# A change to a kernel

A Trainium2 kernel in raw Bass. Each change is traced through the code before it is run; then its result is given, and at the end why.

## The inputs

From the reference program:

~~~python
kernel_name = 'mk_macaron_d1_jaxref_r8_10ee32'
_drawn_inputs = setup_inputs
def setup_inputs(seed: int=0):
    np.random.seed(seed)
    _w = jnp.asarray
    def _L0_attn_setup():
        import jax, jax.numpy as jnp
        import numpy as np
        HEADS = 16
        DIM_HEAD = 64
        B, T, C = (4, 256, 128)
        def apply_rope(x):
            d = x.shape[-1]
            seq_len = x.shape[1]
            inv_freq = 1.0 / 10000.0 ** (jnp.arange(0, d, 2, dtype=jnp.float32) / d)
            pos = jnp.arange(seq_len, dtype=jnp.float32)
            ang = pos[:, None] * inv_freq[None, :]
            sin = jnp.sin(ang)[None]
            cos = jnp.cos(ang)[None]
            x1, x2 = (x[..., 0::2], x[..., 1::2])
            rot = jnp.stack([x1 * cos - x2 * sin, x1 * sin + x2 * cos], axis=-1)
            return rot.reshape(x.shape)
        key = jax.random.key(seed)
        ks = jax.random.split(key, 6)
        inner = HEADS * DIM_HEAD
        w = 0.02
        return {'x': jax.random.normal(ks[0], (B, T, C), dtype=jnp.float32), 'Wq': jax.random.normal(ks[1], (C, inner), dtype=jnp.float32) * w, 'Wk': jax.random.normal(ks[2], (C, inner), dtype=jnp.float32) * w, 'Wv': jax.random.normal(ks[3], (C, inner), dtype=jnp.float32) * w, 'Wo': jax.random.normal(ks[4], (inner, C), dtype=jnp.float32) * w, 'bo': jnp.zeros((C,), dtype=jnp.float32)}
    _L0_attn_in = _L0_attn_setup()
    def _L0_ffn_setup():
        import jax, jax.numpy as jnp
        import numpy as np
        B, S, D = (4, 256, 128)
        E, F = (8, 512)
        key = jax.random.key(seed)
        ks = jax.random.split(key, 5)
        x = jax.random.normal(ks[0], (B, S, D), dtype=jnp.float32)
        switch_w = jax.random.normal(ks[1], (D, E), dtype=jnp.float32) * D ** (-0.5)
        switch_b = jnp.zeros((E,), dtype=jnp.float32)
        w1 = jax.random.normal(ks[2], (E, D, F), dtype=jnp.float32) * D ** (-0.5)
        b1 = jnp.zeros((E, F), dtype=jnp.float32)
        w2 = jax.random.normal(ks[3], (E, F, D), dtype=jnp.float32) * F ** (-0.5)
        b2 = jnp.zeros((E, D), dtype=jnp.float32)
        return {'x': x, 'switch_w': switch_w, 'switch_b': switch_b, 'w1': w1, 'b1': b1, 'w2': w2, 'b2': b2}
    _L0_ffn_in = _L0_ffn_setup()
    _d = {'L0_attn_x': _L0_attn_in['x'], 'L0_attn_Wq': _L0_attn_in['Wq'], 'L0_attn_Wk': _L0_attn_in['Wk'], 'L0_attn_Wv': _L0_attn_in['Wv'], 'L0_attn_Wo': _L0_attn_in['Wo'], 'L0_attn_bo': _L0_attn_in['bo'], 'L0_ffn_switch_w': _L0_ffn_in['switch_w'], 'L0_ffn_switch_b': _L0_ffn_in['switch_b'], 'L0_ffn_w1': _L0_ffn_in['w1'], 'L0_ffn_b1': _L0_ffn_in['b1'], 'L0_ffn_w2': _L0_ffn_in['w2'], 'L0_ffn_b2': _L0_ffn_in['b2']}
    _x0 = _d['L0_attn_x']
    _d['L0_attn_x'] = jax.random.normal(jax.random.fold_in(jax.random.key(seed), 1), (8, 512, 128), dtype=_x0.dtype)
    del _x0
    return _d
def setup_inputs(seed=0):
    import zlib
    import numpy as np
    out = dict(_drawn_inputs(seed))
    spreads = {'L0_attn_bo': (0.0, 0.1),
     'L0_ffn_switch_b': (0.0, 0.1),
     'L0_ffn_b1': (0.0, 0.297),
     'L0_ffn_b2': (0.0, 0.1)}
    factors = {'L0_attn_Wq': 8.0, 'L0_attn_Wk': 8.0, 'L0_attn_Wv': 3.143, 'L0_attn_Wo': 2.935}
    for name, (base, spread) in spreads.items():
        noise = np.random.default_rng([zlib.crc32(name.encode()), seed]).standard_normal(out[name].shape)
        drawn = base * np.exp(spread * noise) if base else spread * noise
        out[name] = jnp.asarray(drawn.astype(out[name].dtype))
    for name, factor in factors.items():
        out[name] = (out[name] * factor).astype(out[name].dtype)
    return out
~~~

## The kernel

This version passes the check below. Parts that the changes do not touch are left out, as marked.

~~~python
from contextlib import ExitStack
import numpy as np
import concourse.bass as bass
from concourse import mybir
B, T, D = 8, 512, 128
TILE = 128
NJ = T // TILE
N = B * T
HEADS, DH = 16, 64
PAIRS = HEADS // 2
EX, F = 8, 512
FC = F // 128
# ... lines 13 to 17 left out
XN, XX, GATE, TOK, ROW = 0, D, 2 * D, 2 * D + 1, 2 * D + 2
NOWHERE = 1 << 20
NPL = B
NRAW = 4
# ... lines 22 to 25 left out
SUPER = [[(3, 0, 4)], [(0, 0, 1), (2, 128, 3)], [(1, 0, 2)]]
NG = 2 * len(SUPER)
def macaron_kernel(nc, x, wq, wk, wv, wo, bo, sw, sb_, w1, b1, w2, b2,
                   c_ident, c_mask, c_upper, c_rope, c_small, c_slots, out):
    f32, f32r, bf16, i32 = mybir.dt.float32, mybir.dt.float32r, mybir.dt.bfloat16, mybir.dt.int32
    ALU, ACT, AX = mybir.AluOpType, mybir.ActivationFunctionType, mybir.AxisListType
    ds = bass.ds
    ctx = ExitStack()
    with ctx:
        def sb(name, shape, dt=f32):
            return ctx.enter_context(nc.sbuf_tensor(name, shape, dt))
        def sem(name):
            return ctx.enter_context(nc.semaphore(name))
        region = nc.dram_tensor("routed_rows", [ROWS, ROW], f32).ap()
        x1 = nc.dram_tensor("x_after_ffn1", [N, D], f32).ap()
# ... lines 41 to 47 left out
        small = sb("small", [128, 2, NJ, EX])
# ... lines 49 to 60 left out
        raw = [sb(f"raw{i}", [128, 512]) for i in range(NRAW)]
        bias_hl = sb("bias_hl", [128, 2, 40], f32r)
        bias_raw = sb("bias_raw", [128, 40])
        PL = [sb(f"payload{i}", [128, NJ, ROW]) for i in range(NPL)]
# ... lines 65 to 67 left out
        var = sb("var", [128, B, NJ])
        rstd = sb("rstd", [128, B, NJ])
        mhalf = sb("mhalf", [128, B, NJ])
        xT = sb("xT", [128, T])
# ... lines 72 to 77 left out
        first = sb("first", [128, NJ])
# ... lines 79 to 83 left out
        rk = sb("rk", [128, NJ, EX])
        posf = sb("posf", [128, NJ])
        pos = [sb(f"pos{i}", [128, NJ], i32) for i in range(NPL)]
        cnt = sb("cnt", [1, EX])
        tiles_e = sb("tiles_e", [1, EX])
        tri = sb("tri", [1, EX, EX])
        ends = sb("ends", [1, EX])
        skip = sb("skip", [1, EX])
        sl_e = sb("sl_e", [1, SLOTS])
        sl_r = sb("sl_r", [1, SLOTS])
# ... lines 94 to 118 stand in the diff
        GT = [PT[0][:, :], PT[1][:, :], cosq[:, :], sink[:, :]]
# ... lines 120 to 125 stand in the diff
        prep, bias_hi, bias_in, bias_ld, bf_ld, w2_ld = [sem(n) for n in (
            "prep", "bias_high", "biases_loaded", "bias_rows", "bf16_consts_loaded", "w2_loaded")]
# ... lines 128 to 135 stand in the diff
            "xT", "xsplit", "hidden", "gelu", "hiddenT", "hiddenT_out", "y", "out")]
        l_var, l_rstd, l_xn, l_t, l_hi, l_lo = [sem("ln_" + n) for n in (
# ... lines 138 to 145 stand in the diff
            if not isinstance(v, int) or v > 0:
                e.wait_ge(s, v)
        def wait_here(e, s, v):
            wait(e, s, v)
            e.sem_inc(tick, 1)
# ... lines 151 to 154 left out
        for w, dst, k in ((wq, wqk, 0), (wk, wqk, 2), (wv, wvs, 0)):
# ... lines 156 to 159 left out
        def xrows(src, b):
            return src.rearrange("(b j p) d -> b p j d", p=TILE, j=NJ)[ds(b, 1)].rearrange("o p j d -> p (o j) d")
        for_router, for_attention = (r_var, r_rstd, r_xn), (l_var, l_rstd, l_xn)
        def pool_rstd(e, m, use, at=0, to=1):
            e.wait_ge(use[0], m + 1)
            nc.gpsimd.tensor_tensor(rstd[:, at:to, :], var[:, at:to, :], mhalf[:, at:to, :], ALU.pow).then_inc(use[1], 1)
        def dve_stats(par, at=0):
# ... lines 167 to 171 left out
        def dve_var(use, at=0, to=1):
            nc.vector.drain()
            nc.vector.tensor_scalar(var[:, at:to, :], mv[:, at:to, :, 1], EPS, None, ALU.add).then_inc(use[0], 1)
        def dve_norm(e, m, par, use, at=0):
            wait(e, use[1], m + 1)
            for j in range(NJ):
                last = nc.vector.tensor_scalar(PL[par][:, j, XN:XN + D], PL[par][:, j, XX:XX + D],
                                               mv[:, at, j, 0:1], rstd[:, at, j:j + 1], ALU.subtract, ALU.mult)
            last.then_inc(use[2], 1)
        def pe_norm_T(par, bankT, done):
            for j in range(NJ):
                last = nc.tensor.transpose(bankT[:, 128 * j:128 * j + 128], PL[par][:, j, XN:XN + D], ident[:, :])
            last.then_inc(done, 1)
# ... lines 185 to 188 left out
        def pe_logits(e, n, bankL):
            e.wait_ge(r_xt, n + 1)
            for j in range(NJ):
                last = nc.tensor.matmul(bankL[:, EX * j:EX * j + EX], xT[:, 128 * j:128 * j + 128], swt[:, :],
                                        start=True, stop=True)
            last.then_inc(r_lg, 1)
        def dve_route(e, n, bankL):
            V_ = nc.vector
            e.wait_ge(r_lg, n + 1)
            V_.tensor_tensor(lg[:, :, :], bankL[:, 0:NJ * EX].rearrange("p (j e) -> p j e", j=NJ), sbias[:, :, :], ALU.add)
            V_.drain()
            V_.tensor_reduce(lmax[:, :], lg[:, :, :], AX.X, ALU.max)
            V_.drain()
            top = lmax[:, :].unsqueeze(2).broadcast_to([128, NJ, EX])
            V_.tensor_tensor(ldiff[:, :, :], lg[:, :, :], top, ALU.subtract).then_inc(r_d, 1)
            V_.tensor_tensor(eq[:, :, :], lg[:, :, :], top, ALU.is_equal)
            V_.drain()
            V_.tensor_tensor(eq[:, :, :], eq[:, :, :], small[:, 0], ALU.mult)
            V_.drain()
            V_.tensor_reduce(first[:, :], eq[:, :, :], AX.X, ALU.max)
            V_.drain()
            V_.tensor_tensor(oh[:, :, :], small[:, 0], first[:, :].unsqueeze(2).broadcast_to([128, NJ, EX]), ALU.is_equal)
            V_.drain()
            V_.tensor_copy(ohb[:, :, :], oh[:, :, :])
            V_.tensor_copy(cumb[:, :], cum[:, :]).then_inc(r_oh, 1)
        def act_exp(e, n):
            e.wait_ge(r_d, n + 1)
            nc.scalar.activation(lexp[:, :, :], ldiff[:, :, :], ACT.Exp).then_inc(r_ex, 1)
        def pe_rank(e, n, bankR):
            e.wait_ge(r_oh, n + 1)
            R = bankR[:, 0:NJ * EX]
            nc.tensor.matmul(R, onesb[:, :], cumb[:, :].unsqueeze(1).broadcast_to([128, NJ, EX]), start=True, stop=False)
            for j in range(NJ - 1):
                nc.tensor.matmul(bankR[:, EX * (j + 1):NJ * EX], onesb[:, :],
                                 ohb[:, j:j + 1, :].broadcast_to([128, NJ - 1 - j, EX]), start=False, stop=False)
            nc.tensor.matmul(R, upperb[:, :], ohb[:, :, :], start=False, stop=True).then_inc(r_rk, 1)
# ... lines 225 to 232 stand in the diff
            V_.tensor_tensor(cum[:, :], cum[:, :], ohsum[:, :], ALU.add)
            V_.drain()
            V_.tensor_reduce(posf[:, :], rk[:, :, :], AX.X, ALU.add)
            e.wait_ge(r_ex, n + 1)
            V_.tensor_reduce(lsum[:, :], lexp[:, :, :], AX.X, ALU.add)
            V_.drain()
            V_.reciprocal(lsum[:, :], lsum[:, :])
            V_.tensor_copy(PL[par][:, :, TOK:TOK + 1].bitcast(i32).rearrange("p j o -> p (j o)"), tokens[:, ds(b * NJ, NJ)])
            V_.drain()
            V_.tensor_scalar(PL[par][:, :, GATE], lsum[:, :], 0.5, None, ALU.mult)
            V_.tensor_copy(pos[par][:, :], posf[:, :]).then_inc(r_pos, 1)
        def pool_scatter(e, n, par):
            wait_here(e, r_pos, n + 1)
            for j in range(NJ):
                nc.gpsimd.indirect_dma_start(region, bass.IndirectOffsetOnAxis(ap=pos[par][:, j:j + 1], axis=0),
                                             PL[par][:, j, :], None).then_inc(r_sc[par], 16)
        def pe_counts(e, k):
            e.wait_ge(r_cnt, 2 * k + 1)
            nc.tensor.matmul(bY[:, 0:EX], onesb[:, :], cumb[:, :], start=True, stop=True).then_inc(r_cnt, 1)
        def dve_table(e, k):
# ... lines 253 to 258 left out
            V_.tensor_copy(cumb[:, :], cum[:, :]).then_inc(r_cnt, 1)
            e.wait_ge(r_cnt, 2 * k + 2)
# ... lines 261 to 265 left out
            V_.tensor_copy(pad_row[:, :], skip[:, :]).then_inc(r_prow, 1)
# ... lines 267 to 316 left out
        def experts_pe(e, k):
# ... lines 318 to 331 left out
            def hidden_T(j, s):
                e.wait_ge(e_g, J + j + 1)
                wait(e, e_ge, J + j - 1)
                for c in range(FC):
                    last = nc.tensor.transpose(bT[s % 2][:, 128 * c:128 * c + 128], G[s % 4][:, 128 * c:128 * c + 128],
# ... lines 337 to 363 left out
        def experts_dve(e, k):
# ... lines 365 to 371 left out
            def last(j, s):
# ... lines 373 to 376 left out
                nc.vector.scalar_tensor_tensor(OUT[s % 4], bY[:, 0:D], XS[s][:, GATE:GATE + 1], XS[s][:, XX:XX + D],
                                               ALU.mult, ALU.add).then_inc(e_o, 1)
# ... lines 379 to 385 left out
        def experts_act(e, k, high=None):
            J = k * SLOTS
            def step(j, s):
                if high and isinstance(j, int) and 1 <= j <= NCH - EX:
                    high(EX + j - 1)
                if tile_at(j):
                    e.wait_ge(e_h, J + j + 1)
                    wait(e, e_gt, J + j - 3)
                    nc.scalar.activation(G[s % 4], bS[s % 2][:, :], ACT.Gelu_apprx_tanh).then_inc(e_g, 1)
                if tile_at(j - 1):
                    t = (s - 1) % RING
                    e.wait_ge(e_gt, J + j)
                    wait(e, e_y, J + j - 4)
                    nc.scalar.activation(GT[t % 4], bT[t % 2][:, :], ACT.Copy).then_inc(e_ge, 1)
            stepped(nc.scalar, step, 1)
        def experts_pool(e, k, dst, low=None):
            def step(j, s):
                if low and isinstance(j, int) and j < NCH - EX:
                    low(EX + j)
                wait_here(e, e_o, k * SLOTS + j + 1)
                nc.gpsimd.indirect_dma_start(
                    dst, bass.IndirectOffsetOnAxis(ap=out_tok[s % 4][:, :], axis=0), OUT[s % 4], None,
                    bounds_check=N - 1, oob_is_err=False).then_inc(e_sc[s % 4], 16)
# ... lines 409 to 415 stand in the diff
                with e.Fori(1, PAIRS // 2) as k:
                    for s in range(2):
                        body(b, k * 2 + s, s, False)
            with e.Fori(1, B) as b:
                for s in range(2):
                    body(b, s, s, True)
                with e.Fori(1, PAIRS // 2) as k:
                    for s in range(2):
# ... lines 424 to 431 stand in the diff
            W = WS[par]
            nc.tensor.matmul(bJ[:, :], W[:, o, :], xTb[:, 0, :], start=True, stop=False)
            nc.tensor.matmul(bJ[:, :], W[:, o, :], xTb[:, 1, :], start=False, stop=False)
            nc.tensor.matmul(bJ[:, :], W[:, o + 1, :], xTb[:, 0, :], start=False, stop=True)\
                .then_inc(s_pq if which == "q" else s_pk, 1)
        def pe_proj_v(pair):
            hi, lo = wvs[:, 0, ds(pair * 128, 128)], wvs[:, 1, ds(pair * 128, 128)]
            for j in range(NJ):
                o_, c = bJ[:, 128 * j:128 * j + 128], slice(128 * j, 128 * j + 128)
                nc.tensor.matmul(o_, xTb[:, 0, c], hi, start=True, stop=False)
                nc.tensor.matmul(o_, xTb[:, 0, c], lo, start=False, stop=False)
                last = nc.tensor.matmul(o_, xTb[:, 1, c], hi, start=False, stop=True)
            last.then_inc(s_pv, 1)
# ... lines 445 to 458 stand in the diff
        def pe_PT(e, i, g):
            G_ = i * NG + g
            e.wait_ge(s_exp, G_ + 1)
            wait(e, s_pt, G_ - 1)
            w = sum(nb for _, _, nb in SUPER[g % 3])
            for c in range(w):
                last = nc.tensor.transpose(bT[g % 2][:, 128 * c:128 * c + 128], P[g % 3][:, 128 * c:128 * c + 128], ident[:, :])
            last.then_inc(s_T, 1)
        def pe_AV(e, i, par, g):
            G_ = i * NG + g
            e.wait_ge(s_pt, G_ + 1)
            if g == 0:
                e.wait_ge(s_vr, i + 1)
                wait(e, s_norm, i)
            hh = g // 3
            for qt, c0, nb in SUPER[g % 3]:
                u = 4 * hh + qt
                for kb in range(nb):
                    last = nc.tensor.matmul(bO[:, DH * u:DH * u + DH], PT[g % 2][:, c0 + 128 * kb:c0 + 128 * kb + 128],
                                            V[par][:, kb, DH * hh:DH * hh + DH], start=(kb == 0), stop=(kb == nb - 1))
            last.then_inc(s_av, 1)
        def pe_OT(e, i, par):
            e.wait_ge(s_norm, i + 1)
            for j in range(NJ):
                last = nc.tensor.transpose(bJ[:, 128 * j:128 * j + 128], O[par][:, j, :, :].rearrange("p h d -> p (h d)"), ident[:, :])
            last.then_inc(s_ot, 1)
        def pe_Wo(e, i, pair, batch, final):
            e.wait_ge(s_ote, i + 1)
            first_ = isinstance(pair, int) and pair == 0
            if first_:
                wait(e, s_x2, batch)
            for j in range(NJ):
                last = nc.tensor.matmul(bY[:, 128 * j:128 * j + 128], OT[:, 128 * j:128 * j + 128],
                                        wos[:, ds(pair, 1), :].rearrange("p o d -> p (o d)"),
                                        start=(first_ and j == 0), stop=final, skip_group_check=True)
            last.then_inc(s_wo, 1)
        def pe_prepare(e, m):
            e.wait_ge(l_xn, m + 1)
            pe_norm_T(1, bJ, l_t)
        def pe_attention(e):
            def body(b, p, s, peeled):
                i = idx(b, p)
                n = i + 1
                par, npar = s, 1 - s
                first = isinstance(b, int) and peeled and s == 0
# ... lines 504 to 579 stand in the diff
                u = 4 * (g // 3) + qt
                last = nc.vector.tensor_reduce(nmax[par][:, u:u + 1], bS[g % 3][:, c0:c0 + 128 * nb], AX.X, ALU.max, negate=True)
            last.then_inc(s_max, 1)
        swap = [c ^ 1 for c in range(32)]
        def dve_rope(e, n, which):
            done, free, read, parts = (s_pq, s_qt, s_qr, s_qv) if which == "q" else (s_pk, s_kt, s_kr, s_kv)
            C_, S_, o = (cosq, sinq, 0) if which == "q" else (cosk, sink, 2)
            e.wait_ge(done, n + 1)
            wait(e, free, n)
            nc.vector.tensor_tensor(C_[:, :], bJ[:, :], rope[:, o, :], ALU.mult)
# ... lines 590 to 595 stand in the diff
            x_ = PL[0][:, :, XX:XX + D]
            nc.vector.tensor_tensor(x_, bY[:, :].rearrange("p (j d) -> p j d", j=NJ), x_, ALU.add).then_inc(s_x2, 1)
            nc.vector.drain()
            dve_stats(0)
            dve_var(for_router)
        def dve_low(e, m):
            e.wait_ge(l_hi, m + 1)
            nc.vector.tensor_tensor(xTn[:, 1, :], bJ[:, :], xTn[:, 0, :], ALU.subtract).then_inc(l_lo, 1)
        def dve_attention(e):
            def norm(i, par):
                e.wait_ge(s_av, i * NG + NG)
                nc.vector.reciprocal(rinv[:, :], rsum[par][:, :])
                nc.vector.drain()
                nc.vector.tensor_tensor(O[par][:, :, :, :].rearrange("p j h d -> p h j d"),
                                        bO[:, :].rearrange("p (h j d) -> p h j d", h=2, j=NJ),
                                        rinv[:, :].rearrange("p (h j) -> p h j", h=2).unsqueeze(3).broadcast_to([128, 2, NJ, DH]),
                                        ALU.mult).then_inc(s_norm, 1)
            def body(b, p, s, peeled):
                i = idx(b, p)
                n = i + 1
                par, npar = s, 1 - s
# ... lines 617 to 660 stand in the diff
                e.wait_ge(s_max, G_ + 1)
                wait(e, s_T, G_ - 2)
                for qt, c0, nb in SUPER[g % 3]:
                    u = 4 * (g // 3) + qt
                    last = nc.scalar.activation(P[g % 3][:, c0:c0 + 128 * nb], bS[g % 3][:, c0:c0 + 128 * nb], ACT.Exp,
                                                bias=nmax[par][:, u:u + 1], accum_out=rsum[par][:, u:u + 1])
                last.then_inc(s_exp, 1)
            def pt_out(i, g):
                G_ = i * NG + g
                e.wait_ge(s_T, G_ + 1)
                wait(e, s_av, G_ - 1)
                w = 128 * sum(nb for _, _, nb in SUPER[g % 3])
                nc.scalar.activation(PT[g % 2][:, 0:w], bT[g % 2][:, 0:w], ACT.Copy).then_inc(s_pt, 1)
            def v_out(n, par):
                e.wait_ge(s_pv, n + 1)
                wait(e, s_av, (n - 1) * NG)
                nc.scalar.activation(V[par][:, :, :], bJ[:, :].rearrange("p (j d) -> p j d", j=NJ), ACT.Copy).then_inc(s_vr, 1)
            def ot_out(i):
                e.wait_ge(s_ot, i + 1)
                wait(e, s_wo, i)
                nc.scalar.activation(OT[:, :], bJ[:, :], ACT.Copy).then_inc(s_ote, 1)
            def high_(m):
# ... lines 683 to 723 stand in the diff
                    last = nc.gpsimd.tensor_tensor(PL[0][:, j, XX:XX + D], PL[0][:, j, XX:XX + D], bo_bc[:, :], ALU.add)
                last.then_inc(s_bo, 1)
# ... lines 726 to 750 stand in the diff
                wait_here(e, l_lo, m + 1)
                e.dma_start(xTb[:, :, :].bitcast(f32), xTn[:, :, :].bitcast(f32)).then_inc(xb_ld, 16)
# ... lines 753 to 777 stand in the diff
            def tokens_in(b):
                sp.dma_start(PL[b][:, :, XX:XX + D], xrows(x, b)).then_inc(x_ld[b], 16)
            tokens_in(0)
            sp.dma_start(ident[:], c_ident).then_inc(c_ld, 16)
            tokens_in(1)
            sp.dma_start(swt[:], sw).then_inc(c_ld, 16)
            tokens_in(2)
            sp.dma_start(small[:], c_small).then_inc(c_ld, 16)
# ... lines 786 to 789 left out
            for dst, src in ((slot_c, c_slots), (bo_bc, bo.rearrange("(o d) -> o d", o=1).broadcast_to([128, D])),
                             (rope, c_rope)):
                sp.dma_start(dst[:], src).then_inc(c_ld2, 16)
# ... lines 793 to 805 left out
        def _(act):
            act.dma_start(bias_raw[:, 0:32], b1.rearrange("e (a c) -> (e a) c", c=32)).then_inc(bias_in, 16)
            act.dma_start(bias_raw[:, 32:40], b2.rearrange("e (a c) -> (e a) c", c=8)).then_inc(bias_in, 16)
            for c in range(NRAW):
                act.dma_start(raw[c][:, :], chunks[c][0]).then_inc(raw_ld[c], 16)
# ... lines 811 to 838 left out
        def _(pool):
# ... lines 840 to 872 left out
        def _(dve):
# ... lines 874 to 907 left out
        def _(pe):
# ... lines 909 to 936 left out
def _constants():
# ... lines 938 to 946 left out
    small = np.zeros((128, 2, NJ, EX), f)
# ... lines 948 to 977 left out
~~~

## The check

Each version is built for the chip and then run in the instruction-level simulator with its race detector on. The run must end, and the outputs must be finite and agree with the reference within bounds. A version can fail by a data race, a semaphore race, a deadlock, NaN or inf, wrong values, a read of memory that it has not written, or a refusal by the build. The simulator fills memory that was never written with NaN and refuses most reads of bytes that still belong to an earlier tile.

## Change 1, to the kernel above

~~~diff
--- before.py
+++ after.py
@@ -94,25 +94,25 @@
         slot_expert = sb("slot_expert", [1, SLOTS], i32)
         slot_row = sb("slot_row", [1, SLOTS], i32)
         pad_row = sb("pad_row", [1, EX], i32)
-        QT = [sb(f"qT{i}", [128, T]) for i in range(2)]
-        KT = [sb(f"kT{i}", [128, T]) for i in range(2)]
-        cosq, sinq, cosk, sink = [sb(n, [128, T]) for n in ("x_cosq", "x_sinq", "x_cosk", "x_sink")]
+        QL = sb("q_low", [128, T], f32r)
+        QD = [sb(f"q_stack{i}", [128, 2, T], f32r) for i in range(2)]
+        KD = [sb(f"k_stack{i}", [128, 2, 2, T], f32r) for i in range(2)]
+        spare = [PL[i][:, :, :].rearrange("p j c -> p (j c)")[:, 512 * h:512 * h + 512] for i in range(2, NPL) for h in range(2)]
+        cosq, sinq, cosk, sink = spare[0:4]
+        RQ, RK = spare[11], raw[0][:, :]
         P = [sb(f"P{i}", [128, 512]) for i in range(3)]
         ge, ge2 = [P[i][0:1, 0:SLOTS * EX].rearrange("p (s e) -> p s e", e=EX) for i in range(2)]
         cmp32 = P[2][0:1, 0:EX * 32].rearrange("p (e s) -> p e s", s=32)
-        PT = [sb(f"PT{i}", [128, 512]) for i in range(2)]
-        V = [sb(f"V{i}", [128, NJ, 128]) for i in range(2)]
-        O = [sb(f"O{i}", [128, NJ, 2, DH]) for i in range(2)]
-        OT = sb("OT", [128, T])
+        PT, flatV, flatO, OT = spare[4:6], spare[6:8], spare[8:10], spare[10]
+        V = [t.rearrange("p (j d) -> p j d", j=NJ) for t in flatV]
+        O = [t.rearrange("p (j h d) -> p j h d", j=NJ, h=2) for t in flatO]
         WS = [sb(f"WS{i}", [128, 4, 128], f32r) for i in range(2)]
         xTb = sb("xTb", [128, 2, T], f32r)
         xTn = sb("xTn", [128, 2, T], f32r)
         nmax = [sb(f"nmax{i}", [128, 8]) for i in range(2)]
         rsum = [sb(f"rsum{i}", [128, 8]) for i in range(2)]
         rinv = sb("rinv", [128, 8])
-        flatV = [t[:, :, :].rearrange("p j d -> p (j d)") for t in V]
-        flatO = [t[:, :, :, :].rearrange("p j h d -> p (j h d)") for t in O]
-        XS = [t[:, 0:ROW] for t in (*QT, *KT, sinq, cosk, *flatV)]
+        XS = [t[:, 0:ROW] for t in (RQ, xT, sinq, cosk, *flatV)] + [sb("rows6", [128, ROW])[:, :], sb("rows7", [128, ROW])[:, :]]
         XH = [sb(f"xh{i}", [128, 128], f32r) for i in range(2)]
         XL = [sb(f"xl{i}", [128, 128], f32r) for i in range(2)]
         G = [P[0][:, :], P[1][:, :], P[2][:, :], flatO[0]]
@@ -120,6 +120,7 @@
         OUT = [OT[:, 128 * i:128 * i + 128] for i in range(4)]
         out_tok = [sb(f"out_tok{i}", [128, 1], i32) for i in range(4)]
         bank = [ctx.enter_context(nc.psum_tensor(f"bank{i}", [128, 512], f32)) for i in range(8)]
+        bLG, bRK = bank[2][:, 256:512], bank[2][:, 384:512]
         bS, bT, bJ, bO, bY = bank[0:3], bank[3:5], bank[5], bank[6], bank[7]
         c_ld, c_ld2, raw_hi, raw_lo = [sem(n) for n in ("consts_loaded", "late_consts_loaded", "raw_high", "raw_low")]
         raw_ld = [sem(f"raw_loaded{i}") for i in range(NRAW)]
@@ -128,8 +129,8 @@
         spare_st = sem("spare_rows_stored")
         x_ld = [sem(f"x_loaded{i}") for i in range(NPL)]
         r_sc = [sem(f"rows_scattered{i}") for i in range(NPL)]
-        r_var, r_rstd, r_xn, r_t, r_xt, r_lg, r_d, r_ex, r_oh, r_rk, r_rkr, r_pos, r_cnt, r_prow, r_tab, r_pad = [sem("router_" + n) for n in (
-            "var", "rstd", "normed", "transposed", "xT", "logits", "diff", "exp", "onehot", "rank", "rank_read", "pos", "counts", "pad_rows", "table", "padded")]
+        r_var, r_rstd, r_xn, r_t, r_xt, r_lg, r_d, r_ex, r_oh, r_rk, r_pos, r_cnt, r_prow, r_tab, r_pad = [sem("router_" + n) for n in (
+            "var", "rstd", "normed", "transposed", "xT", "logits", "diff", "exp", "onehot", "rank", "pos", "counts", "pad_rows", "table", "padded")]
         e_ld = [sem(f"tile_loaded{i}") for i in range(RING)]
         e_sc = [sem(f"tile_scattered{i}") for i in range(4)]
         e_tx, e_xs, e_h, e_g, e_gt, e_ge, e_y, e_o = [sem("expert_" + n) for n in (
@@ -138,8 +139,9 @@
             "var", "rstd", "normed", "transposed", "high", "low")]
         ws_ld = [sem("ws_loaded0"), sem("ws_loaded1")]
         xb_ld, tick, phase = sem("xTb_loaded"), sem("tick"), sem("phase")
-        s_pq, s_pk, s_pv, s_qr, s_kr, s_vr, s_qv, s_kv, s_qt, s_kt = [sem("a_" + n) for n in (
-            "proj_q", "proj_k", "proj_v", "q_read", "k_read", "v_read", "q_parts", "k_parts", "q_roped", "k_roped")]
+        s_pq, s_pk, s_pv, s_qr, s_kr, s_vr, s_qv, s_kv, s_qt, s_kt, s_qh, s_kh, s_ql, s_kl = [sem("a_" + n) for n in (
+            "proj_q", "proj_k", "proj_v", "q_read", "k_read", "v_read", "q_parts", "k_parts", "q_roped", "k_roped", "q_high", "k_high", "q_low", "k_low")]
+        qk_ld = [sem("qk_stacked0"), sem("qk_stacked1")]
         s_S, s_max, s_exp, s_T, s_pt, s_av, s_norm, s_ot, s_ote, s_wo, s_x2, s_bo = [sem("a_" + n) for n in (
             "scores", "max", "exp", "PT", "PT_out", "AV", "norm", "OT", "OT_out", "wo", "x2", "bo")]
         def wait(e, s, v):
@@ -225,8 +227,7 @@
         def dve_position(e, n, b, par, bankR):
             V_ = nc.vector
             e.wait_ge(r_rk, n + 1)
-            V_.tensor_tensor(rk[:, :, :], bankR[:, 0:NJ * EX].rearrange("p (j e) -> p j e", j=NJ), small[:, 1], ALU.add)\
-                .then_inc(r_rkr, 1)
+            V_.tensor_tensor(rk[:, :, :], bankR[:, 0:NJ * EX].rearrange("p (j e) -> p j e", j=NJ), small[:, 1], ALU.add)
             V_.tensor_reduce(ohsum[:, :], oh[:, :, :].rearrange("p j e -> p e j"), AX.X, ALU.add)
             V_.drain()
             V_.tensor_tensor(rk[:, :, :], rk[:, :, :], oh[:, :, :], ALU.mult)
@@ -409,7 +410,7 @@
             stepped(nc.gpsimd, step, 0)
             for s in range(4):
                 e.wait_ge(e_sc[s], 16 * (SLOTS // 4) * (k + 1))
-        def attention(e, body, middle=None):
+        def attention(e, body):
             for b in range(1):
                 for s in range(2):
                     body(b, s, s, True)
@@ -424,8 +425,10 @@
                         body(b, k * 2 + s, s, False)
         def idx(b, p):
             return b * PAIRS + p
+        def stacked(n, par):
+            return (n - par) * 32 + 64
         def pe_proj(e, n, which, par, xbatch):
-            if which == "q":
+            if which == "k":
                 e.wait_ge(ws_ld[par], (n - par) * 8 + 16)
                 e.wait_ge(xb_ld, (xbatch + 1) * 16)
             o = 0 if which == "q" else 2
@@ -445,14 +448,14 @@
         def pe_scores(e, i, par, g):
             G_ = i * NG + g
             if g == 0:
-                e.wait_ge(s_qt, i + 1)
-                e.wait_ge(s_kt, i + 1)
+                e.wait_ge(qk_ld[par], stacked(i, par))
             wait(e, s_exp, G_ - 2)
-            h = slice(64 * (g // 3), 64 * (g // 3) + 64)
+            h = g // 3
             S = bS[g % 3]
             for qt, c0, nb in SUPER[g % 3]:
-                nc.tensor.matmul(S[:, c0:c0 + 128 * nb], QT[par][h, 128 * qt:128 * qt + 128], KT[par][h, 0:128 * nb],
-                                 start=True, stop=False)
+                for part in range(2):
+                    nc.tensor.matmul(S[:, c0:c0 + 128 * nb], QD[par][:, h, 128 * qt:128 * qt + 128],
+                                     KD[par][:, h, part, 0:128 * nb], start=(part == 0), stop=False)
                 last = nc.tensor.matmul(S[:, c0 + 128 * (nb - 1):c0 + 128 * nb], identb[:, :], maskb[:, :],
                                         start=False, stop=True)
             last.then_inc(s_S, 1)
@@ -504,76 +507,76 @@
                 router = peeled and s == 1 and not isinstance(b, int)
                 pe_scores(e, i, par, 2)
                 pe_PT(e, i, 0)
-                if peeled and s == 1:
-                    e.wait_ge(l_lo, b + 2)
-                elif first:
-                    e.wait_ge(s_vr, 1)
-                else:
-                    e.wait_ge(s_ote, i - 1)
-                pe_proj(e, n, "q", npar, b + (p + 1) // PAIRS)
+                e.wait_ge(s_qr, n + 1)
+                pe_proj_v((p + 1) % PAIRS)
                 pe_scores(e, i, par, 3)
                 pe_PT(e, i, 1)
                 pe_AV(e, i, par, 0)
-                e.wait_ge(s_qr, n + 1)
-                pe_proj(e, n, "k", npar, None)
                 pe_scores(e, i, par, 4)
+                e.wait_ge(s_vr, n + 1)
+                if not first:
+                    pe_OT(e, i - 1, npar)
                 pe_PT(e, i, 2)
                 pe_AV(e, i, par, 1)
-                e.wait_ge(s_kr, n + 1)
-                pe_proj_v((p + 1) % PAIRS)
                 pe_scores(e, i, par, 5)
-                if not first:
-                    e.wait_ge(s_vr, n + 1)
-                    pe_OT(e, i - 1, npar)
                 pe_PT(e, i, 3)
-                pe_AV(e, i, par, 2)
-                if router:
-                    e.wait_ge(r_xn, b + 8)
-                    e.wait_ge(s_ote, i)
-                    pe_norm_T(0, bJ, r_t)
-                pe_scores(e, n, npar, 0)
-                pe_PT(e, i, 4)
-                pe_AV(e, i, par, 3)
-                if router:
-                    pe_logits(e, b + 7, bJ)
-                if peeled and s == 0:
-                    if not first:
-                        e.wait_ge(s_ote, i)
-                    else:
-                        e.wait_ge(s_vr, n + 1)
-                    pe_prepare(e, b + 1)
-                pe_scores(e, n, npar, 1)
-                pe_PT(e, i, 5)
-                pe_AV(e, i, par, 4)
                 if not first:
                     if peeled and s == 0:
                         pe_Wo(e, i - 1, PAIRS - 1, b, True)
                     else:
                         pe_Wo(e, i - 1, 0 if peeled else p - 1, b, False)
+                if peeled and s == 0:
+                    pe_prepare(e, b + 1)
+                if router:
+                    e.wait_ge(r_xn, b + 8)
+                    pe_norm_T(0, bJ, r_t)
+                pe_AV(e, i, par, 2)
+                if not peeled:
+                    e.wait_ge(s_ote, i)
+                    pe_proj(e, n + 1, "k", par, b + (p + 2) // PAIRS)
+                pe_scores(e, n, npar, 0)
+                pe_PT(e, i, 4)
+                if router:
+                    pe_logits(e, b + 7, bLG)
+                pe_AV(e, i, par, 3)
+                if peeled and s == 0:
+                    e.wait_ge(l_lo, b + 2)
+                if peeled:
+                    pe_proj(e, n + 1, "k", par, b + (p + 2) // PAIRS)
+                else:
+                    e.wait_ge(s_kr, n + 2)
+                    pe_proj(e, n + 1, "q", par, None)
+                pe_scores(e, n, npar, 1)
+                pe_PT(e, i, 5)
+                pe_AV(e, i, par, 4)
+                if peeled:
+                    e.wait_ge(s_kr, n + 2)
+                    pe_proj(e, n + 1, "q", par, None)
                 pe_AV(e, i, par, 5)
                 if router:
-                    pe_rank(e, b + 7, bJ)
-                    wait_here(e, r_rkr, b + 8)
+                    pe_rank(e, b + 7, bRK)
             pe_prepare(e, 0)
             e.wait_ge(l_lo, 1)
-            pe_proj(e, 0, "q", 0, 0)
+            pe_proj(e, 0, "k", 0, 0)
+            e.wait_ge(s_kr, 1)
+            pe_proj(e, 0, "q", 0, None)
             e.wait_ge(s_qr, 1)
-            pe_proj(e, 0, "k", 0, None)
-            e.wait_ge(s_kr, 1)
             pe_proj_v(0)
+            e.wait_ge(s_vr, 1)
+            pe_proj(e, 1, "k", 1, 0)
+            e.wait_ge(s_kr, 2)
+            pe_proj(e, 1, "q", 1, None)
             pe_scores(e, 0, 0, 0)
             pe_scores(e, 0, 0, 1)
             attention(nc.tensor, body)
             i = B * PAIRS - 1
-            e.wait_ge(s_ote, i)
+            e.wait_ge(s_qr, i + 3)
             pe_OT(e, i, 1)
             pe_Wo(e, i, PAIRS - 1, B, True)
             e.wait_ge(r_xn, 8 + B)
-            e.wait_ge(s_ote, i + 1)
             pe_norm_T(0, bJ, r_t)
-            pe_logits(e, B + 7, bJ)
-            e.wait_ge(r_oh, B + 8)
-            pe_rank(e, B + 7, bJ)
+            pe_logits(e, B + 7, bLG)
+            pe_rank(e, B + 7, bRK)
         def dve_max(e, i, par, g):
             e.wait_ge(s_S, i * NG + g + 1)
             for qt, c0, nb in SUPER[g % 3]:
@@ -590,6 +593,20 @@
             nc.vector.stream_shuffle(S_[:, :], bJ[:, :], mask=swap).then_inc(read, 1)
             e.wait_ge(read, n + 1)
             nc.vector.tensor_tensor(S_[:, :], S_[:, :], rope[:, o + 1, :], ALU.mult).then_inc(parts, 1)
+        def halves():
+            return ((0, slice(0, DH), slice(DH, 128)), (1, slice(DH, 128), slice(0, DH)))
+        def dve_k_low(e, n, par):
+            e.wait_ge(s_kh, n + 1)
+            for h, own, _ in halves():
+                last = nc.vector.tensor_tensor(KD[par][own, h, 1, :], RK[own, :], KD[par][own, h, 0, :], ALU.subtract)
+            last.then_inc(s_kl, 1)
+        def dve_q_low(e, n, par):
+            e.wait_ge(s_qh, n + 1)
+            if not isinstance(n, int) or n > 0:
+                e.wait_ge(qk_ld[1 - par], stacked(n - 1, 1 - par))
+            for h, own, _ in halves():
+                last = nc.vector.tensor_tensor(QL[own, :], RQ[own, :], QD[par][own, h, :], ALU.subtract)
+            last.then_inc(s_ql, 1)
         def dve_x2(e, b1_):
             e.wait_ge(s_wo, b1_ * PAIRS)
             e.wait_ge(s_bo, b1_)
@@ -617,44 +634,53 @@
                 prepare = peeled and s == 0
                 router = peeled and s == 1 and not isinstance(b, int)
                 dve_max(e, i, par, 2)
-                dve_rope(e, n, "q")
+                dve_k_low(e, n, npar)
+                if router:
+                    dve_x2(e, b)
                 dve_max(e, i, par, 3)
-                dve_rope(e, n, "k")
+                dve_q_low(e, n, npar)
                 if prepare:
                     e.wait_ge(x_ld[1], (b + 3) * 16)
                     dve_stats(1)
                     dve_var(for_attention)
-                if router:
-                    dve_x2(e, b)
                 dve_max(e, i, par, 4)
                 if prepare:
                     dve_norm(e, b + 1, 1, for_attention)
                 if router:
                     dve_norm(e, b + LN_AFTER, 0, for_router)
                 dve_max(e, i, par, 5)
-                dve_max(e, n, npar, 0)
                 if prepare:
                     dve_low(e, b + 1)
+                if not peeled:
+                    dve_rope(e, n + 1, "k")
+                dve_max(e, n, npar, 0)
+                dve_rope(e, n + 1, "k" if peeled else "q")
                 dve_max(e, n, npar, 1)
                 if router:
-                    dve_route(e, b + 7, bJ)
+                    dve_route(e, b + 7, bLG)
+                if peeled:
+                    dve_rope(e, n + 1, "q")
                 norm(i, par)
                 if router:
-                    dve_position(e, b + 7, b - 1, 0, bJ)
+                    dve_position(e, b + 7, b - 1, 0, bRK)
             e.wait_ge(x_ld[1], 32)
             dve_stats(1)
             dve_var(for_attention)
             dve_norm(e, 0, 1, for_attention)
             dve_low(e, 0)
+            dve_rope(e, 0, "k")
             dve_rope(e, 0, "q")
-            dve_rope(e, 0, "k")
+            dve_k_low(e, 0, 0)
+            dve_q_low(e, 0, 0)
+            dve_rope(e, 1, "k")
+            dve_rope(e, 1, "q")
             dve_max(e, 0, 0, 0)
             dve_max(e, 0, 0, 1)
             attention(nc.vector, body)
             dve_x2(e, B)
             dve_norm(e, B + LN_AFTER, 0, for_router)
-            dve_route(e, B + 7, bJ)
-            dve_position(e, B + 7, B - 1, 0, bJ)
+            dve_route(e, B + 7, bLG)
+            dve_position(e, B + 7, B - 1, 0, bRK)
         def act_attention(e):
             def exps(i, par, g):
                 G_ = i * NG + g
@@ -683,41 +709,53 @@
                 e.wait_ge(l_t, m + 1)
                 wait(e, xb_ld, m * 16)
                 nc.scalar.activation(xTn[:, 0, :], bJ[:, :], ACT.Copy).then_inc(l_hi, 1)
+            def stack_high(n, par, which):
+                ready, done, R, dst = (s_qt, s_qh, RQ, QD[par]) if which == "q" else (s_kt, s_kh, RK, KD[par][:, :, 0, :])
+                e.wait_ge(ready, n + 1)
+                wait(e, s_S, (n - 1) * NG)
+                for h, own, _ in halves():
+                    last = nc.scalar.activation(dst[own, h, :], R[own, :], ACT.Copy)
+                last.then_inc(done, 1)
             def body(b, p, s, peeled):
                 i = idx(b, p)
                 n = i + 1
                 par, npar = s, 1 - s
                 first = isinstance(b, int) and peeled and s == 0
                 router = peeled and s == 1 and not isinstance(b, int)
+                stack_high(n, npar, "k")
                 for g in range(NG):
                     if g < NG - 1:
                         exps(i, par, g + 1)
                     else:
                         exps(n, npar, 0)
-                    if g == 4 and router:
+                    pt_out(i, g)
+                    if g == 0:
+                        stack_high(n, npar, "q")
+                        v_out(n, npar)
+                    if g == 1 and not first:
+                        ot_out(i - 1)
+                    if g == 3 and peeled and s == 0:
+                        high_(b + 1)
+                    if g == 3 and router:
                         act_xT(e, b + 7, bJ)
-                    pt_out(i, g)
-                    if g == 2:
-                        v_out(n, npar)
-                    if g == 3 and not first:
-                        ot_out(i - 1)
-                    if g == 4 and peeled and s == 0:
-                        high_(b + 1)
                 if router:
                     act_exp(e, b + 7)
             high_(0)
+            stack_high(0, 0, "k")
             v_out(0, 0)
+            stack_high(0, 0, "q")
             exps(0, 0, 0)
             attention(nc.scalar, body)
             ot_out(B * PAIRS - 1)
             act_xT(e, B + 7, bJ)
             act_exp(e, B + 7)
         def pool_attention(e):
-            def add(n, par, which):
-                parts, done, dst, C_, S_ = (s_qv, s_qt, QT, cosq, sinq) if which == "q" else (s_kv, s_kt, KT, cosk, sink)
+            def add(n, which):
+                parts, done, R, read, C_, S_ = (s_qv, s_qt, RQ, s_ql, cosq, sinq) if which == "q" else \
+                    (s_kv, s_kt, RK, s_kl, cosk, sink)
                 e.wait_ge(parts, n + 1)
-                wait(e, s_S, (n - 1) * NG)
-                nc.gpsimd.tensor_tensor(dst[par][:, :], C_[:, :], S_[:, :], ALU.add).then_inc(done, 1)
+                wait(e, read, n)
+                nc.gpsimd.tensor_tensor(R[:, :], C_[:, :], S_[:, :], ALU.add).then_inc(done, 1)
             def bias(b):
                 e.wait_ge(x_ld[0], (b + 2) * 16)
                 for j in range(NJ):
@@ -726,25 +764,28 @@
             def body(b, p, s, peeled):
                 i = idx(b, p)
                 router = peeled and s == 1 and not isinstance(b, int)
-                add(i + 1, 1 - s, "q")
-                add(i + 1, 1 - s, "k")
                 if peeled and s == 0:
                     pool_rstd(e, b + 1, for_attention)
                     if not isinstance(b, int):
                         bias(b - 1)
                 if router:
                     pool_rstd(e, b + LN_AFTER, for_router)
+                add(i + 2, "k")
+                add(i + 2, "q")
+                if router:
                     pool_scatter(e, b + 7, 0)
             pool_rstd(e, 0, for_attention)
-            add(0, 0, "q")
-            add(0, 0, "k")
+            add(0, "k")
+            add(0, "q")
+            add(1, "k")
+            add(1, "q")
             attention(nc.gpsimd, body)
             bias(B - 1)
             pool_rstd(e, B + LN_AFTER, for_router)
             pool_scatter(e, B + 7, 0)
         def sp_attention(e):
             def load_w(n, par, pair):
-                wait_here(e, s_pk, n - 1)
+                wait_here(e, s_pq, n - 1)
                 e.dma_start(WS[par][:, :, :].bitcast(f32), wqk[:, :, ds(pair * 128, 128)].bitcast(f32)).then_inc(ws_ld[par], 16)
             def next_x(m):
                 wait_here(e, s_pv, m * PAIRS)
@@ -753,25 +794,46 @@
             def tokens_of(m, batch):
                 wait_here(e, l_t, m)
                 e.dma_start(PL[1][:, :, XX:XX + D], xrows(x1, batch)).then_inc(x_ld[1], 16)
+            def residual(b):
+                wait_here(e, r_sc[0], (b + 1) * 64)
+                e.dma_start(PL[0][:, :, XX:XX + D], xrows(x1, b)).then_inc(x_ld[0], 16)
+            def stack_k(n, par):
+                wait_here(e, s_kl, n + 1)
+                for h, own, other in halves():
+                    e.dma_start(KD[par][other, h, :, :].bitcast(f32), KD[par][own, h, :, :].bitcast(f32)).then_inc(qk_ld[par], 16)
+            def stack_q(n, par):
+                wait_here(e, s_ql, n + 1)
+                for h, own, other in halves():
+                    e.dma_start(QD[par][other, h, :].bitcast(f32), QL[own, :].bitcast(f32)).then_inc(qk_ld[par], 16)
+            def body(b, p, s, middle=None):
+                i = idx(b, p)
+                stack_k(i + 1, 1 - s)
+                if middle:
+                    middle()
+                stack_q(i + 1, 1 - s)
+                load_w(i + 3, 1 - s, (p + 3) % PAIRS)
+            def batch(b):
+                tokens_of(b + 1, (b + 1) % B)
+                if not isinstance(b, int):
+                    residual(b - 1)
+                for s in range(2):
+                    body(b, s, s)
+                with nc.sync.Fori(1, PAIRS // 2 - 1) as k:
+                    for s in range(2):
+                        body(b, k * 2 + s, s)
+                body(b, PAIRS - 2, 0, lambda: next_x(b + 1))
+                body(b, PAIRS - 1, 1)
             tokens_of(0, 0)
             load_w(0, 0, 0)
             load_w(1, 1, 1)
             next_x(0)
-            def residual(b):
-                wait_here(e, r_sc[0], (b + 1) * 64)
-                e.dma_start(PL[0][:, :, XX:XX + D], xrows(x1, b)).then_inc(x_ld[0], 16)
-            def batch(b):
-                tokens_of(b + 1, (b + 1) % B)
-                with nc.sync.Fori(0, PAIRS // 2 - 1) as k:
-                    for s in range(2):
-                        load_w(idx(b, k * 2 + s + 2), s, k * 2 + s + 2)
-                residual(b)
-                for s in range(2):
-                    load_w(idx(b, PAIRS + s), s, s)
-                next_x(b + 1)
+            stack_k(0, 0)
+            stack_q(0, 0)
+            load_w(2, 0, 2)
             batch(0)
             with nc.sync.Fori(1, B) as b:
                 batch(b)
+            residual(B - 1)
         block = ctx.enter_context(nc.Block())
         @block.sync
         def _(sp):
~~~

### Trace

1. The hunks, in order.
- Buffers: `QT`, `KT` go; f32r `QL`, `QD`, `KD` and `rows6/7` come. `cosq..sink`, `PT`, `V`, `O`, `OT`, `RQ` become slices of `PL[2..7]`. `RK` is `raw[0]`, `XS[1]` is `xT`.
- PSUM: `bLG = bank[2][:, 256:512]`, `bRK = bank[2][:, 384:512]`.
- Semaphores: `r_rkr` removed; `s_qh, s_kh, s_ql, s_kl, qk_ld[0..1]` added.
- `dve_position` loses its `r_rkr` increment; `attention` loses an argument.
- `stacked()` added; the load waits of `pe_proj` move to "k".
- `pe_scores` waits on `qk_ld` and issues two matmuls over 128 partitions.
- PE body: the q and k projections run two pairs ahead; logits and rank go to bank 2; `wait_here(e, r_rkr, b + 8)` removed.
- DVE: `dve_k_low`, `dve_q_low`, new order.
- ACT: `stack_high`; `act_xT` moves to g == 3.
- Pool: `add` writes `RQ/RK`, new order.
- SP: `stack_k`, `stack_q`; `load_w` waits on `s_pq`; `residual` moves.

2. Space and aliases. A `PL` row holds 4 × 258 = 1032 floats, so two slices of 512 fit, and 6 × 2 = 12 slices cover `spare[0..11]`. Fifteen 2 KiB tensors leave (30 KiB); 2 + 8 + 16 + about 2 = 28 KiB arrive, so SBUF use shrinks. Attention itself names only `PL[0]` and `PL[1]`. The lines that order the first router's scatters and the `raw` conversion before these aliases are left out.

3. Is the stacked product right and fully written? For head h, ACT writes the high part to `QD[par][own, h]` and `stack_q` copies `QL[own]` to `QD[par][other, h]`. `KD[own, h, 0]` is high, `KD[own, h, 1]` is low, and `stack_k` copies both to `other`. Part 0 gives (q_hi + q_lo)·k_hi, part 1 gives (q_hi + q_lo)·k_lo. All 128 partitions are written. Both SBUF inputs of the subtractions start at `own`, and both DMA sides are bitcast to f32, so there is no cast on the SP queue.

4. `qk_ld` counts. A pair issues 4 DMAs × 16 = 64. `stacked(0,0)` = 64, `stacked(1,1)` = 64, `stacked(2,0)` = 128, `stacked(64,0)` = 2112 = 33 × 64. Can pair n+2's increments fill pair n's wait? `stack_k(n+2)` needs `s_kl ≥ n+3`, behind `stack_high` with `s_S ≥ (n+1)·6`, so PE has passed its wait. DVE's wait in `dve_q_low(n+1)` precedes `dve_k_low(n+2)`. The same `s_S` wait closes the overwrite of `KD`/`QD`. Pool's `wait(e, read, n)` closes `RK`/`RQ`, since `s_kl` follows `s_kh`.

5. Progress, prologue. PE k0, `s_kr` 1, q0, `s_qr` 1, v0, `s_vr` 1, k1, `s_kr` 2, q1. ACT's `stack_high(0,k)` needs `s_kt` 1 from `add(0,"k")`, which needs only rope k0. `load_w(2)` waits `s_pq ≥ 1`, the last reader of `WS[0]`. Every wait is met.

6. Progress, i = 0. `s_qr ≥ 2` precedes v1; `v_out(1)` gives `s_vr` 2. `pe_prepare(1)` needs `l_xn` 2, made after `dve_max(0,4)`, whose scores came earlier. `high_(1)` at g == 3 gives `l_hi` 2, `dve_low` gives `l_lo` 2, then k2 waits `ws_ld[0] ≥ 32`. For non-peeled i = 2: `s_ote ≥ 2`, k4, scores(3,0), `s_kr ≥ 5`, q4; DVE ropes k, max(3,0), ropes q, in matching order. No cycle appears.

7. Batch switch and tail. At i = 6, v7 brings `s_pv` to 8, which `next_x(1)` awaits; k7 and q7 were issued at i = 5. k8 waits `xb_ld ≥ 32` with (6+2)//8 = 1. `residual(0)` at b = 1 waits `r_sc[0] ≥ 64` and gives `x_ld[0]` 32, which `bias(0)` awaits. `dve_x2(1)` at i = 9 waits `s_wo ≥ 8`, reached at i = 8. The tail waits `s_qr ≥ 66`, and rope q65 supplies it. Each `bJ` write has its guard: `s_qr`, `s_vr`, `s_ote` (inside `pe_Wo`), `l_lo`, `r_xt` (inside `pe_logits`), `s_kr`.

8. Bank 2 now has two tenants. `bS = bank[0:3]`, so groups g = 2 and g = 5 use bank 2, columns 0:256 (`SUPER[2] = [(1, 0, 2)]`). Logits take columns 256:288 and rank 384:416, on all 128 partitions. The bytes are disjoint. The Trainium skill, page "PSUM — Partial Sum Buffer", states that two different engines on one bank and quadrant collide even at disjoint columns, reads against reads included, and that guards must go by bank.

9. First router trip, b = 1, i = 9, G = 54 + g. Is `pe_logits(e, 8, bLG)` ordered against `exps(9, 5)`, which reads bank 2 and brings `s_exp` to 60? PE's waits before it are these:
- `pe_scores(10, 0)`: `s_exp ≥ 58`.
- `pe_PT(9, 4)`: `s_exp ≥ 59`, `s_pt ≥ 57`.
- `pe_logits`: `r_xt ≥ 9`.

ACT's order is exps(4), pt_out(3), `act_xT`, exps(5). All of these waits are met before exps(5) starts. In the other direction, exps(5) waits `s_max ≥ 60` and `s_T ≥ 57`; neither follows the logits matmul. PE's write to bank 2 and ACT's read of bank 2 are unordered, and both are released at about the same moment, by the end of `act_xT`.

10. Second place: `dve_route` reads `bLG`. It follows `dve_max(10, 1)`, whose scores waited `s_exp ≥ 59`, and rope k11, whose projection followed `pe_AV(9, 3)` with `s_pt ≥ 58`, that is pt_out(3). Neither implies `s_exp` 60, so DVE's read and exps(9, 5) are also unordered on bank 2.

11. Third place: the removed `r_rkr` wait. `pe_rank` itself is safe, behind `pe_AV(9, 5)` and `r_oh`. The next PE instruction is `pe_scores(10, 2)`, which waits only `s_exp ≥ 60` and writes bank 2, while `dve_position` reads `bRK` after `r_rk ≥ 9`. Nothing holds the scores back, so this is a PE write against a DVE read in one bank.

12. Values. `start=True` clears written-bits, not data. Each group in bank 2 (scores, logits, rank) is issued whole on PE before the next begins, so no open sum loses its bits.

13. Weighing. Semaphore counts agree, no deadlock was found, and the arithmetic holds. The printed earlier code kept logits and rank in `bJ` behind semaphores; the change puts them in a live score bank with three unordered cross-engine pairs on every router trip. The first met should be logits against exps(9, 5) at b = 1. The missing order holds on every schedule, and the check counts a bank conflict as a data race. A pass would need the detector to compare bytes only. The forecast is a data race on bank 2.

Verdict before the run: it fails with a data race (chance of passing: 22 in 100).

### Result

The version failed with a data race.

~~~text
PsumBankConflict: PSUM bank conflict (core 0): PE WRITE(bank2) and the earlier DVE READ(bank2) both use PSUM bank 2, partitions 0-31, and nothing orders them: the earlier instruction is DVE instruction #694 and engine PE is only synchronized with DVE instructions through #693.
Prior Instruction I-4333 : DVE TensorReduce wait:S[a_scores]>=R[DVE_tmp_4330] out=[dt.float32@nmax1_set+5:[[8, 128], [1, 1]]] in=[dt.float32@bank2_set:[[512, 128], [1, 256]]] op=AluOpType.max axis=AxisListType.X negate=True  update:S[a_max]++1
Current Instruction I-7941 :  PE Matmult wait:S[router_xT]>=R[PE_tmp_7909] out=[dt.float32@bank2_set+256:[[512, 128], [1, 8]]] in=[dt.float32@swt_set:[[8, 128], [1, 8]], dt.float32@xT_set:[[512, 128], [1, 128]]] start_tensor_calc=True stop_tensor_calc=True tile_size=(128, 128) tile_position=(0, 0) 
~~~

## Trying a fix

The PE write is a logits matmul of `pe_logits(e, b + 7, bLG)`, at bank 2 column 256. The earlier read is DVE #694, output `nmax1` + 5, so `dve_max` of group 5 in a `par` 1 pair; with b = 1 that is pair 9. PE knows DVE only through #693: `pe_PT(e, i, 4)` proves `s_exp` 59 and `act_xT` precedes `exps(9, 1, 5)`. Step 9 found this gap but named the ACT reader. Moving logits from `bJ` to `bLG` opened it. The repair must hold logits until `s_exp` is 60, which implies `s_max` 60 and so covers both readers, and step 10's `dve_route` through `r_lg`. Step 11's slip is the same: `pe_scores(e, i, par, 2)` may overtake the read of `bRK`, so the dropped `r_rkr` increment and wait must return.

~~~diff
--- before.py
+++ after.py
@@ -130,6 +130,6 @@
         x_ld = [sem(f"x_loaded{i}") for i in range(NPL)]
         r_sc = [sem(f"rows_scattered{i}") for i in range(NPL)]
-        r_var, r_rstd, r_xn, r_t, r_xt, r_lg, r_d, r_ex, r_oh, r_rk, r_pos, r_cnt, r_prow, r_tab, r_pad = [sem("router_" + n) for n in (
-            "var", "rstd", "normed", "transposed", "xT", "logits", "diff", "exp", "onehot", "rank", "pos", "counts", "pad_rows", "table", "padded")]
+        r_var, r_rstd, r_xn, r_t, r_xt, r_lg, r_d, r_ex, r_oh, r_rk, r_rkr, r_pos, r_cnt, r_prow, r_tab, r_pad = [sem("router_" + n) for n in (
+            "var", "rstd", "normed", "transposed", "xT", "logits", "diff", "exp", "onehot", "rank", "rank_read", "pos", "counts", "pad_rows", "table", "padded")]
         e_ld = [sem(f"tile_loaded{i}") for i in range(RING)]
         e_sc = [sem(f"tile_scattered{i}") for i in range(4)]
@@ -228,5 +228,6 @@
             V_ = nc.vector
             e.wait_ge(r_rk, n + 1)
-            V_.tensor_tensor(rk[:, :, :], bankR[:, 0:NJ * EX].rearrange("p (j e) -> p j e", j=NJ), small[:, 1], ALU.add)
+            V_.tensor_tensor(rk[:, :, :], bankR[:, 0:NJ * EX].rearrange("p (j e) -> p j e", j=NJ), small[:, 1], ALU.add)\
+                .then_inc(r_rkr, 1)
             V_.tensor_reduce(ohsum[:, :], oh[:, :, :].rearrange("p j e -> p e j"), AX.X, ALU.add)
             V_.drain()
@@ -538,4 +539,5 @@
                 pe_PT(e, i, 4)
                 if router:
+                    e.wait_ge(s_exp, i * NG + NG)
                     pe_logits(e, b + 7, bLG)
                 pe_AV(e, i, par, 3)
@@ -556,4 +558,5 @@
                 if router:
                     pe_rank(e, b + 7, bRK)
+                    wait_here(e, r_rkr, b + 8)
             pe_prepare(e, 0)
             e.wait_ge(l_lo, 1)
~~~

Logits now follow both group-5 readers, rank follows `r_oh`, and the next bank 2 scores follow `r_rkr`. Neither wait closes a cycle: `exps(i, par, 5)` needs only scores and transposes already issued, and `dve_position` needs only work issued before rank. The `r_rkr` count is b + 8, as in the passing kernel. The tail is covered by `pe_PT` of group 5. The remaining risk is a fault later than i = 9, or in the aliases, that the first stop hid. Chance of passing: 82 in 100.

The patched version passed the check.

The run confirms that the patched version has no bank conflict and ends with right values; it was not run on a chip. The patch cures the fault and keeps logits and rank in bank 2. It gives up the overlap of logits with `exps(i, par, 5)` and makes PE wait at the trip's end until DVE has read the rank. The `r_rkr` lines were not run alone, so their need rests on the code.

"PE knows DVE only through #693: `pe_PT(e, i, 4)` proves `s_exp` 59" names too little. That wait reaches `dve_max` of group 4. The wait for `r_xn` reaches further, to `dve_norm`, which stands just before the reduce.

"must hold logits until `s_exp` is 60" and "must return" are too strong. Another bank for the logits, if they are also ordered against that bank's other users, or a wait for `r_pos` after rank, would also serve.

"needs only work issued before rank" leaves out rank itself, and "needs only scores and transposes" leaves out the DVE and Pool work up to `dve_norm`. PE has waited for that already, so no cycle follows.

## Why change 1 failed

The Trainium skill, page "PSUM — Partial Sum Buffer", decides the case: two engines on one bank and quadrant need an order between them, whichever columns they touch. Before the change the logits and rank went to `bJ`, which no `dve_max` and no `exps` reads, and `r_rkr` kept PE off the rank until DVE had read it.

On a chip. That page says an overlap raises `PSUM_COLLISION` and the reader mostly gets wrong data, here the row maximum.

The trace in hindsight. Steps 8 and 9 decided it: right bank, right write, but a different reader. Step 9 tested the logits only against `exps(9, 5)` and missed `dve_max(9, 5)`, which reads bank 2 first. Its list of PE's waits also leaves out, among others, `r_xn` and `qk_ld`; neither reaches that reduce.

Step 13 is false twice. "three unordered cross-engine pairs": there are at least four. "The first met should be logits against exps(9, 5)": the message names the DVE reduce.

The pairs of steps 9, 10 and 11 hold in the code, but no run showed them. The patched version orders all three. Step 2 rested on left-out lines; the patched version keeps those aliases and passes.

To carry over. When a matmul output moves into unused columns of a PSUM bank that holds live data, list every instruction that reads or writes that bank in the same 32-partition quadrants, the reduction as well as the activation. For each, find what orders it with the new write and the new read wherever the two run on different engines. Disjoint columns in the same quadrant give no protection.
